# A change to a kernel

A Trainium2 kernel in Tile for eight cores. Each change is traced through the code before it is run; then its result is given, and at the end why.

## The inputs

From the reference program:

~~~python
kernel_name = 'mk_seq_postln_d1_jaxref_r4_e78b05'
~~~

The reference program's inputs, by name, type and shape, before any split over the cores:

~~~text
L0_attn_x: bfloat16 [2, 4096, 256]
L0_attn_w_q: bfloat16 [256, 256]
L0_attn_w_k: bfloat16 [256, 256]
L0_attn_w_v: bfloat16 [256, 256]
L0_attn_g_q: bfloat16 [16]
L0_attn_g_k: bfloat16 [16]
L0_attn_w_o: bfloat16 [256, 256]
L0_attn_b_o: bfloat16 [256]
L0_attn_gamma: bfloat16 [256]
L0_attn_beta: bfloat16 [256]
L0_ffn_w_gate: bfloat16 [704, 256]
L0_ffn_w_up: bfloat16 [704, 256]
L0_ffn_w_down: bfloat16 [256, 704]
~~~

## The kernel

This version passes the check below.

~~~python
import concourse.bass as bass
from concourse import mybir
from contextlib import ExitStack
F = mybir.dt.float32
B = mybir.dt.bfloat16
H = mybir.dt.float16
I32 = mybir.dt.int32
ACTF = mybir.ActivationFunctionType
ALU = mybir.AluOpType
AX = mybir.AxisListType
ET = mybir.EngineType
SHARP = 15.0
THR = 0.27
NT = 32
SLACK = 0.6
WARM = 0.62
DUTY = 1150.0
MAGIC = 1.5 * 2.0**22
CHUNKS = ((0, 512), (512, 256), (768, 128), (896, 128))
SEGS = ((0,), (1,), (2,), (3,), (4, 5), (6, 7))
class Sched:
    def __init__(self):
        self.now = 0.0
        self.free = dict(dve=0.0, pool=0.0, pe=0.0, act=0.0)
        self.pm = 0.0
        self.holder = None
        self.credit = 0.0
        self.tasks = []
        self.limit = dict(proj=2, quant=2)
    def add(self, gen, kind=None, gate=None):
        t = [gen, 0.0, None, kind, gate]
        t[2] = next(gen)
        self.tasks.append(t)
        return t
    def live(self):
        seen = {}
        for t in list(self.tasks):
            if t[4] and not t[4]():
                continue
            seen[t[3]] = seen.get(t[3], 0) + 1
            if seen[t[3]] <= self.limit.get(t[3], 1):
                yield t
    def blocked(self, t):
        return t[2][1] in (1, 2) and self.holder is not None
    def _issue(self, t):
        chain, flag = t[2]
        start = max(self.now, t[1])
        if flag in (1, 2):
            start = max(start, self.pm)
        for e, c in chain:
            if e == "pe":
                self.credit += c * 1100.0
                c *= WARM
            start = max(start, self.free[e]) + c
            self.free[e] = start
            start += 0.12
        if flag in (1, 3):
            self.pm = start
        if flag == 2:
            self.holder = t
        if flag == 3:
            self.holder = None
        t[1] = start
        try:
            t[2] = next(t[0])
        except StopIteration:
            self.tasks.remove(t)
            print('DBG done', t[0].__name__, round(self.now,1), round(t[1],1), flush=True)
    def step(self, dt, pe):
        self.free["pe"] = max(self.free["pe"], self.now) + pe
        n = 0
        progress = True
        while progress and n < 6:
            progress = False
            for t in self.live():
                if self.blocked(t):
                    continue
                chain, flag = t[2]
                first = chain[0][0] if chain else None
                ready = t[1]
                if flag in (1, 2):
                    ready = max(ready, self.pm)
                if first == "pe":
                    if ready > self.free["pe"] + 0.05:
                        continue
                    if self.free["pe"] + chain[0][1] * WARM > self.now + dt + SLACK:
                        continue
                    if any(self.free[e] > self.now + 1.6 for e, _ in chain[1:]):
                        continue
                elif first is not None:
                    if ready > max(self.now, self.free[first]) + 0.2 or self.free[first] > self.now + 1.2:
                        continue
                self._issue(t)
                n += 1
                progress = True
                break
        self.now += dt
    def force(self, t):
        print('DBG force', round(self.now,1), t[0].__name__, t[0].gi_frame.f_lineno, 'ready', round(t[1],1), t[2], {k:round(v,1) for k,v in self.free.items()}, flush=True)
        if self.blocked(t):
            t = self.holder
        self.now = max(self.now, t[1], self.pm if t[2][1] in (1, 2) else 0.0)
        self._issue(t)
    def drain(self, until=None):
        while self.tasks and (until is None or until in self.tasks):
            best = None
            for t in self.live():
                if self.blocked(t):
                    continue
                r = max(t[1], self.pm if t[2][1] in (1, 2) else 0.0, self.now)
                if best is None or r < best[0] - 1e-9:
                    best = (r, t)
            self.now = max(self.now, best[0])
            self._issue(best[1])
def input_shard_spec():
    return {"L0_attn_x": ("core_a", None, None)}
def kernel(tc, ins, outs):
    nc = tc.nc
    out = outs[0]
    V, S, G, T = nc.vector, nc.scalar, nc.gpsimd, nc.tensor
    with ExitStack() as es:
        cp = es.enter_context(tc.sbuf_pool(name="const", bufs=1))
        wk = es.enter_context(tc.sbuf_pool(name="work", bufs=2))
        mp = es.enter_context(tc.sbuf_pool(name="mod", bufs=5))
        psS = es.enter_context(tc.psum_pool(name="psS", bufs=2))
        psA = es.enter_context(tc.psum_pool(name="psA", bufs=1))
        psM = es.enter_context(tc.psum_pool(name="psM", bufs=1))
        es.enter_context(tc.manual_schedule(engines={ET.PE, ET.Activation, ET.DVE, ET.Pool, ET.SP}))
        xs = ins["L0_attn_x"][0, :, :]
        xb = cp.tile([128, NT, 256], B, name="xb", tag="big")
        xTh = [cp.tile([128, 2, 2048], B, name=f"xT{i}", tag=f"xT{i}") for i in range(2)]
        xo = cp.tile([128, 8, 256], B, name="xo")
        xoT = cp.tile([128, 2, 1024], B, name="xoT")
        wraw = cp.tile([128, 3, 2, 256], B, name="wraw")
        gam = cp.tile([128, 2], B, name="gam")
        bet = cp.tile([128, 2], B, name="bet")
        grow = cp.tile([128, 2, 16], B, name="grow")
        bo = cp.tile([128, 256], B, name="bo")
        wo = cp.tile([128, 4, 256], B, name="wo")
        pre = cp.tile([128, 1], F, name="pre")
        def load_xb(b, eng):
            rows = xs[512 * b : 512 * b + 512, :]
            eng.dma_start(out=xb[:, 4 * b : 4 * b + 4, :], in_=rows.rearrange("(t p) d -> p t d", p=128))
        def load_xT(b, eng):
            for k in range(2):
                o = 512 * (b % 4)
                eng.dma_start_transpose(out=xTh[b // 4][:, k, o : o + 512], in_=xs[512 * b : 512 * b + 512, 128 * k : 128 * k + 128])
        def xT(b):
            return xTh[b // 4][:, :, 512 * (b % 4) : 512 * (b % 4) + 512]
        def load_w(i, n, eng):
            eng.dma_start(out=wraw[:, i], in_=ins["L0_attn_w_" + n][:, :].rearrange("(k p) n -> p k n", p=128))
        def load_xo(q0, nq, eng):
            rows = xs[bass.ds((pid % 4) * 1024 + q0, nq), :]
            eng.dma_start(out=xo[:, q0 // 128 : (q0 + nq) // 128, :], in_=rows.rearrange("(t p) d -> p t d", p=128))
        def load_xoT(q0, nq, eng):
            for k in range(2):
                eng.dma_start_transpose(out=xoT[:, k, q0 : q0 + nq], in_=xs[bass.ds((pid % 4) * 1024 + q0, nq), 128 * k : 128 * k + 128])
        G.dma_start(out=gam[:], in_=ins["L0_attn_gamma"][:].rearrange("(k p) -> p k", p=128))
        G.dma_start(out=bet[:], in_=ins["L0_attn_beta"][:].rearrange("(k p) -> p k", p=128))
        load_xb(0, S)
        load_w(1, "k", S)
        load_xT(0, S)
        pid = nc.sync.partition_id()
        load_xo(*CHUNKS[0], nc.sync)
        load_w(0, "q", nc.sync)
        load_xoT(*CHUNKS[0], nc.sync)
        load_w(2, "v", nc.sync)
        for i, n in enumerate(("q", "k")):
            nc.sync.dma_start(out=grow[:, i, :], in_=ins["L0_attn_g_" + n][:].unsqueeze(0).to_broadcast((128, 16)))
        wkeep = wraw[:, 0].rearrange("p k n -> p (k n)")
        for b in range(1, 8):
            load_xb(b, nc.sync)
            load_xT(b, nc.sync)
        wov = ins["L0_attn_w_o"][:, :].rearrange("(b j e d) n -> j d b e n", b=2, j=4, e=2, d=16)
        for c in CHUNKS[1:]:
            load_xo(*c, nc.sync)
            load_xoT(*c, nc.sync)
        nc.sync.dma_start(out=bo[:], in_=ins["L0_attn_b_o"][:].unsqueeze(0).to_broadcast((128, 256)))
        idb = cp.tile([128, 128], B, name="idb")
        idh = cp.tile([128, 128], H, name="idh")
        idf = cp.tile([128, 128], F, name="idf")
        bm = cp.tile([128, 8], F, name="bm")
        mk = cp.tile([128, 2], F, name="mk")
        gamf = cp.tile([128, 2], F, name="gamf")
        wqk = cp.tile([128, 2, 2, 256], B, name="wqk")
        betb = cp.tile([128, 2, 128], B, name="betb")
        bias = cp.tile([128, 2, 256], B, name="bias")
        Gk = cp.tile([128, 8], H, name="Gk")
        Gq = cp.tile([128, 2, 4, 32], H, name="Gq")
        Vp = cp.tile([128, NT, 2, 144], B, name="Vp")
        V.memset(pre[:], 0.0)
        S.activation(pre[:], pre[:], ACTF.Sigmoid)
        G.memset(idf[:], 0.0)
        G.affine_select(out=idf[:], in_=idf[:], compare_op=ALU.not_equal, fill=1.0, base=0, pattern=[[-1, 128]], channel_multiplier=1)
        V.tensor_copy(idb[:], idf[:])
        V.tensor_copy(idh[:], idf[:])
        cb = cp.tile([128, 2, 256], F, name="cb", tag="fa")
        Cg = cp.tile([128, 2, 256], B, name="Cg")
        G.memset(cb[:], -1.0 / 256)
        for k in range(2):
            G.affine_select(out=cb[:, k, :], in_=cb[:, k, :], compare_op=ALU.not_equal, fill=255.0 / 256, base=128 * k, pattern=[[-1, 256]], channel_multiplier=1)
        G.tensor_copy(gamf[:], gam[:])
        for k in range(2):
            G.tensor_scalar(Cg[:, k, :], cb[:, k, :], gamf[:, k : k + 1], 0.0, ALU.mult, ALU.add)
        for k in range(2):
            G.tensor_copy(betb[:, k, :], bet[:, k : k + 1].to_broadcast((128, 128)))
        G.memset(bm[:], 1.0)
        G.affine_select(out=bm[:], in_=bm[:], compare_op=ALU.is_ge, fill=0.0, base=0, pattern=[[-16, 8]], channel_multiplier=1)
        G.affine_select(out=bm[:], in_=bm[:], compare_op=ALU.is_ge, fill=0.0, base=15, pattern=[[16, 8]], channel_multiplier=-1)
        def late_memsets():
            G.memset(Vp[:, :, :, 128:144], 0.0)
            G.memset(wo[:], 0.0)
            for j in range(4):
                for b in range(2):
                    nc.sync.dma_start(out=wo[32 * j : 32 * j + 16, 2 * b : 2 * b + 2, :], in_=wov[j, :, b])
        def consts2():
            m16 = cp.tile([128, 16], F, name="m16")
            gqf = cp.tile([128, 2], F, name="gqf")
            g1 = cp.tile([128, 2, 16], F, name="g1")
            gqm = cp.tile([128, 8], F, name="gqm")
            def pool_part():
                G.tensor_scalar(gqm[:], bm[:], gqf[:, 0:1], 0.0, ALU.mult, ALU.add)
                for e in range(2):
                    src = gqm[:].rearrange("p (j e) -> p j e", e=2)[:, :, e : e + 1]
                    G.tensor_copy(Gq[:, e], src.to_broadcast((128, 4, 32)))
            return [
                lambda: V.tensor_reduce(mk[:, 0:1], bm[:].rearrange("p (j e) -> p j e", e=2)[:, :, 0], axis=AX.X, op=ALU.add),
                lambda: V.tensor_reduce(mk[:, 1:2], bm[:].rearrange("p (j e) -> p j e", e=2)[:, :, 1], axis=AX.X, op=ALU.add),
                lambda: V.tensor_reduce(m16[:], idf[:].rearrange("p (h d) -> p d h", h=8), axis=AX.X, op=ALU.add),
                lambda: V.tensor_tensor(g1[:], grow[:], m16[:].unsqueeze(1).to_broadcast((128, 2, 16)), ALU.mult),
                lambda: V.tensor_reduce(gqf[:], g1[:], axis=AX.X, op=ALU.add),
                lambda: V.tensor_scalar(Gk[:], bm[:], gqf[:, 1:2], None, ALU.mult),
                pool_part,
            ]
        kT = cp.tile([128, 2, 4096], H, name="kT")
        qm = cp.tile([128, 2, 2, 1024], H, name="qm")
        gq = cp.tile([128, 4, 1024], B, name="gq")
        wgT = cp.tile([128, 2, 2, 704], B, name="wgT")
        wdT = cp.tile([128, 6, 256], B, name="wdT")
        late = {}
        def rsqrt_ops(dst, src, n, tag):
            t1 = wk.tile([128, n], F, name="rs1", tag="rs1" + tag)
            t2 = wk.tile([128, n], F, name="rs2", tag="rs2" + tag)
            ops = [
                lambda: V.tensor_scalar(t1[:].bitcast(I32), src.bitcast(I32), 1, None, ALU.logical_shift_right),
                lambda: V.tensor_scalar(t1[:].bitcast(I32), t1[:].bitcast(I32), -1.0, float(0x5F1FFFF9), ALU.mult, ALU.add),
            ]
            for it, (c0, c1) in enumerate(((-0.703952253, 1.68191391), (-0.5, 1.5))):
                ops += [
                    lambda: V.tensor_tensor(t2[:], t1[:], t1[:], ALU.mult),
                    lambda c0=c0: V.scalar_tensor_tensor(t2[:], t2[:], c0, src, ALU.mult, ALU.mult),
                    lambda c1=c1, it=it: V.scalar_tensor_tensor(dst if it == 1 else t1[:], t2[:], c1, t1[:], ALU.add, ALU.mult),
                ]
            return ops
        def rsqrt(*a):
            for op in rsqrt_ops(*a):
                op()
        def sigma_ops(mv, n, tag, sig, fl):
            ve = wk.tile([128, n], F, name="ve", tag="ve" + tag)
            rs = wk.tile([128, n], F, name="rstd", tag="rstd" + tag)
            return (
                [lambda: V.tensor_scalar(ve[:], mv[:, :, 1], 1e-5, None, ALU.add)]
                + rsqrt_ops(rs[:], ve[:], n, "ln" + tag)
                + [lambda: V.tensor_tensor(sig, ve[:], rs[:], ALU.mult), lambda: V.tensor_scalar(fl, ve[:], 1e-24, None, ALU.mult)]
            )
        def ln_stats(src, n, tag):
            st = wk.tile([128, n, 6], F, name="st", tag="st" + tag)
            mv = wk.tile([128, n, 2], F, name="mv", tag="mv" + tag)
            for i in range(n):
                V.bn_stats(st[:, i, :], src[i])
            for i in range(n):
                V.bn_aggr(mv[:, i, :], st[:, i, :])
            return mv
        def ln_rstd(mv, n, tag):
            ve = wk.tile([128, n], F, name="ve", tag="ve" + tag)
            V.tensor_scalar(ve[:], mv[:, :, 1], 1e-5, None, ALU.add)
            rs = wk.tile([128, n], F, name="rstd", tag="rstd" + tag)
            rsqrt(rs[:], ve[:], n, "ln" + tag)
            return rs
        def quant(dst, src, ng):
            n = ng * 16
            am = wk.tile([128, ng], F, name="am", tag="am")
            sc = wk.tile([128, ng], F, name="scl", tag="scl")
            inv = wk.tile([128, ng], F, name="inv", tag="inv")
            a = wk.tile([128, n], F, name="qa", tag="qa")
            p = wk.tile([128, n], F, name="qp", tag="qp")
            g3 = lambda ap: ap.rearrange("p (g k) -> p g k", k=16)
            u = n / 960.0
            yield [("dve", 2 * u + 0.4 + ng * 0.0084)], 0
            V.tensor_reduce(am[:], g3(src), axis=AX.X, op=ALU.max, apply_absolute_value=True)
            V.tensor_scalar(sc[:], am[:], (1.0 + 2.0**-22) / 6.0, 1e-12, ALU.mult, ALU.max)
            V.reciprocal(inv[:], sc[:])
            V.tensor_tensor(g3(a[:]), g3(src), inv[:].unsqueeze(2).to_broadcast((128, ng, 16)), ALU.mult)
            yield [("dve", 2 * u + 0.3)], 0
            V.tensor_scalar(p[:].bitcast(I32), a[:].bitcast(I32), 0x7F800000, None, ALU.bitwise_and)
            V.tensor_scalar(p[:], p[:], 1.0, MAGIC, ALU.max, ALU.mult)
            V.tensor_tensor(a[:], a[:], p[:], ALU.add)
            yield [("dve", 2 * u + 0.2)], 0
            V.tensor_tensor(a[:], a[:], p[:], ALU.subtract)
            V.tensor_tensor(g3(dst), g3(a[:]), sc[:].unsqueeze(2).to_broadcast((128, ng, 16)), ALU.mult)
        done = set()
        c2 = lambda ap: ap.rearrange("p a t c -> p (a t c)")
        hd = lambda ap: ap.rearrange("p a t (h d) -> p (a t h) d", d=16)
        def sigma(sf, src, nt):
            yield [("dve", 0.45 * nt)], 0
            mv = ln_stats([src[:, i, :] for i in range(nt)], nt, "p")
            yield [("dve", 2.0)], 0
            for op in sigma_ops(mv, nt, "p", sf[:, 0, :nt], sf[:, 1, :nt]):
                op()
        def norm2(kh, parts, nt):
            kb = wk.tile([128, 2, nt, 128], F, name="kb", tag="kb")
            h = (nt + 1) // 2
            for pi, (xT, sf, w, b) in enumerate(parts):
                cs = slice(128 * b, 128 * b + 128)
                for lo, hi in ((0, h), (h, nt)) if nt > 1 else ((0, 1),):
                    fin = hi == nt
                    yield [("pe", 0.214 * (hi - lo) + 0.05)] + ([("dve", 0.05 + 0.2 * nt)] if fin else []), (3 if nt > 1 else 1) if fin else 2
                    if lo == 0:
                        pk = psM.tile([128, 4, 128], F, name="pk", tag="pm")
                    for i in range(lo, hi):
                        for k in range(2):
                            T.matmul(pk[:, i, :], lhsT=xT[:, k, 128 * i : 128 * i + 128], rhs=wqk[:, w, k, cs], start=(k == 0), stop=(k == 1))
                for i in range(nt):
                    V.scalar_tensor_tensor(kb[:, pi, i, :], bias[:, w, cs], sf[:, 0, i : i + 1], pk[:, i, :], ALU.mult, ALU.add)
            sq = wk.tile([128, 2, nt, 128], F, name="sq", tag="sq", bufs=1)
            yield [("pool", 0.2 + 0.56 * nt)], 0
            G.tensor_tensor(c2(sq[:]), c2(kb[:]), c2(kb[:]), ALU.mult)
            yield from unit(kh, kb, sq, [p[1] for p in parts], nt)
        def unit(kh, kb, sq, sfs, nt):
            n2 = wk.tile([128, 64], F, name="n2", tag="n2")
            rn = wk.tile([128, 64], F, name="rn", tag="rn")
            nh = 16 * nt
            yield [("dve", 0.1 + 0.27 * nt)], 0
            V.tensor_reduce(n2[:, :nh], hd(sq[:]), axis=AX.X, op=ALU.add)
            yield [("dve", 1.9)], 0
            norm_floor(n2, sfs, nt)
            rsqrt(rn[:, :nh], n2[:, :nh], nh, "n")
            yield [("pool", 0.2 + 0.56 * nt)], 0
            G.tensor_tensor(hd(kh[:]), hd(kb[:]), rn[:, :nh].unsqueeze(2).to_broadcast((128, nh, 16)), ALU.mult)
        def norm_floor(n2, sfs, nt):
            for pi, sf in enumerate(sfs):
                v = n2[:, 8 * nt * pi : 8 * nt * pi + 8 * nt].rearrange("p (t h) -> p t h", h=8)
                V.tensor_tensor(v, v, sf[:, 1, :nt].unsqueeze(2).to_broadcast((128, nt, 8)), ALU.max)
        def put(kh, pi, nt, is_q, tok0, b):
            n = 128 * nt
            yield [("pe", 0.107 * nt + 0.05), ("dve", (0.25 + 0.28 * nt) if is_q else (0.12 + 0.07 * nt))], 1
            pt = psM.tile([128, 512], H, name="pt", tag="pm")
            for i in range(nt):
                T.transpose(pt[:, 128 * i : 128 * i + 128], kh[:, pi, i, :], idh[:])
            if is_q:
                for e in range(2):
                    V.tensor_scalar(qm[:, b, e, tok0 : tok0 + n], pt[:, :n], mk[:, e : e + 1], None, ALU.mult)
                done.add(("q", tok0, b))
            else:
                V.tensor_copy(kT[:, b, tok0 : tok0 + n], pt[:, :n])
        def vpart(xT, b, t0):
            nt = 4
            cs = slice(128 * b, 128 * b + 128)
            yield [("pe", 0.2), ("act", 0.2), ("dve", 0.1)], 1
            pg = psM.tile([128, 4, 8], F, name="pg", tag="pm")
            for i in range(nt):
                T.matmul(pg[:, i, :], lhsT=kT[:, b, 128 * (t0 + i) : 128 * (t0 + i) + 128], rhs=Gk[:], start=True, stop=True)
            gk = wk.tile([128, 4, 8], F, name="gk", tag="gk")
            S.activation(gk[:], pg[:], ACTF.Sigmoid)
            V.tensor_scalar(gk[:], gk[:], 0.75, 0.25, ALU.mult, ALU.add)
            for lo, hi in ((0, 2), (2, 4)):
                yield [("pe", 0.48)] + ([("dve", 0.68)] if lo else []), 3 if lo else 2
                if lo == 0:
                    pv = psM.tile([128, 4, 128], F, name="pv", tag="pm")
                for i in range(lo, hi):
                    for k in range(2):
                        T.matmul(pv[:, i, :], lhsT=xT[:, k, 128 * i : 128 * i + 128], rhs=wraw[:, 2, k, cs], start=(k == 0), stop=(k == 1))
            vmul(t0, b, pv, gk)
        def vmul(t0, b, pv, gk):
            V.tensor_tensor(
                Vp[:, t0 : t0 + 4, b, 0:128].rearrange("p t (h d) -> p t h d", d=16),
                pv[:].rearrange("p t (h d) -> p t h d", d=16),
                gk[:].unsqueeze(3).to_broadcast((128, 4, 8, 16)),
                ALU.mult,
            )
            done.add((t0 // 4, b))
        def projk(blk):
            src = xb[:, 4 * blk : 4 * blk + 4, :]
            sf = wk.tile([128, 2, 4], F, name="sf", tag="sf")
            yield from sigma(sf, src, 4)
            kh = wk.tile([128, 2, 4, 128], H, name="kh", tag="kh")
            yield from norm2(kh, [(xT(blk), sf, 1, 0), (xT(blk), sf, 1, 1)], 4)
            for b in range(2):
                yield from put(kh, b, 4, False, 512 * blk, b)
                yield from vpart(xT(blk), b, 4 * blk)
        def projq(q0, nq):
            nt = nq // 128
            sf = wk.tile([128, 2, 4], F, name="sf", tag="sf")
            yield from sigma(sf, xo[:, q0 // 128 : q0 // 128 + nt, :], nt)
            kh = wk.tile([128, 2, nt, 128], H, name="kh", tag="kh")
            x_ = xoT[:, :, q0 : q0 + nq]
            yield from norm2(kh, [(x_, sf, 0, 0), (x_, sf, 0, 1)], nt)
            for b in range(2):
                yield from put(kh, b, nt, True, q0, b)
            yield from gateq(q0, nq)
        def second(xTs, sfs, kb, sq):
            kh = wk.tile([128, 2, 4, 128], H, name="kh", tag="kh")
            yield from unit(kh, kb, sq, sfs, 4)
            yield from put(kh, 0, 4, False, 0, 1)
            yield from put(kh, 1, 4, True, 0, 1)
            yield from vpart(xTs[0], 1, 0)
        def gateq(q0, nq):
            for b in range(2):
                for e in range(2):
                    yield [("pe", 0.45), ("act", 0.5), ("dve", 0.4)], 1
                    pg = psM.tile([128, 512], F, name="pgq", tag="pm")
                    T.matmul(pg[:, :nq], lhsT=Gq[:, e].rearrange("p j d -> p (j d)"), rhs=qm[:, b, e, q0 : q0 + nq], start=True, stop=True)
                    sg = wk.tile([128, 512], F, name="sg", tag="sg", bufs=1)
                    S.activation(sg[:, :nq], pg[:, :nq], ACTF.Sigmoid)
                    V.tensor_scalar(gq[:, 2 * b + e, q0 : q0 + nq], sg[:, :nq], 0.75, 0.25, ALU.mult, ALU.add)
            done.add(("gq", q0))
        def startup():
            A = psS.tile([128, 3, 512], F, name="ps", tag="ps")
            Bt = psS.tile([128, 3, 512], F, name="ps", tag="ps")
            pm = psM.tile([128, 512], F, name="pm", tag="pm")
            pv = psA.tile([128, 4, 128], F, name="acc", tag="acc")
            src = [xb[:, 0:4, :], xo[:, 0:4, :]]
            xTs = [xT(0), xoT[:, :, 0:512]]
            sfs = [wk.tile([128, 2, 4], F, name="sf", tag="sf") for _ in range(2)]
            for a in range(2):
                pw = (A, Bt)[a][:, 2, :].rearrange("p (k n) -> p k n", k=2)
                for ko in range(2):
                    for k in range(2):
                        T.matmul(pw[:, ko, :], lhsT=Cg[:, k, 128 * ko : 128 * ko + 128], rhs=wraw[:, 1 - a, k, :], start=(k == 0), stop=(k == 1))
                S.activation(wqk[:, 1 - a], pw, ACTF.Copy)
            for i in (1, 0):
                for k in range(2):
                    T.matmul(pm[:, 256 * i : 256 * i + 256], lhsT=betb[:, k, :], rhs=wraw[:, i, k, :], start=(k == 0), stop=(k == 1))
            S.activation(bias[:], pm[:].rearrange("p (i n) -> p i n", i=2), ACTF.Copy)
            mvk = ln_stats([src[0][:, i, :] for i in range(4)], 4, "s")
            st = wk.tile([128, 4, 6], F, name="st", tag="stq")
            mvq = wk.tile([128, 4, 2], F, name="mv", tag="mvq")
            ok = sigma_ops(mvk, 4, "s", sfs[0][:, 0], sfs[0][:, 1])
            oq = sigma_ops(mvq, 4, "p", sfs[1][:, 0], sfs[1][:, 1])
            other = [lambda i=i: V.bn_stats(st[:, i, :], src[1][:, i, :]) for i in range(4)]
            other += [lambda i=i: V.bn_aggr(mvq[:, i, :], st[:, i, :]) for i in range(4)]
            while ok or other:
                if ok:
                    ok.pop(0)()
                if other:
                    other.pop(0)()
            diag = wk.tile([128, 8, 128], B, name="diag", tag="h")
            for i in range(4):
                G.tensor_scalar(diag[:, i, :], idb[:], sfs[0][:, 0, i : i + 1], 0.0, ALU.mult, ALU.add)
            c2ops = consts2()
            for op in oq:
                op()
                if c2ops:
                    c2ops.pop(0)()
            for i in range(4):
                G.tensor_scalar(diag[:, 4 + i, :], idb[:], sfs[1][:, 0, i : i + 1], 0.0, ALU.mult, ALU.add)
            for op in c2ops:
                op()
            late_memsets()
            sq = wk.tile([128, 2, 4, 128], F, name="sq", tag="sq", bufs=1)
            kh = wk.tile([128, 2, 4, 128], H, name="kh", tag="kh")
            n2 = wk.tile([128, 64], F, name="n2", tag="n2")
            rn = wk.tile([128, 64], F, name="rn", tag="rn")
            nops = []
            for a in range(2):
                w = 1 - a
                pk = A[:, a, :].rearrange("p (t c) -> p t c", c=128)
                for i in range(4):
                    for k in range(2):
                        T.matmul(pk[:, i, :], lhsT=xTs[a][:, k, 128 * i : 128 * i + 128], rhs=wqk[:, w, k, 0:128], start=(i == 0 and k == 0), stop=False)
                for i in range(4):
                    T.matmul(pk[:, i, :], lhsT=diag[:, 4 * a + i, :], rhs=bias[:, w, 0:128], start=False, stop=(i == 3))
                S.activation(sq[:, a], pk, ACTF.Square)
                cs = slice(32 * a, 32 * a + 32)
                nops.append(
                    [
                        lambda a=a, cs=cs: V.tensor_reduce(n2[:, cs], sq[:, a].rearrange("p t (h d) -> p (t h) d", d=16), axis=AX.X, op=ALU.add),
                        lambda a=a, cs=cs: norm_floor(n2[:, cs], [sfs[a]], 4),
                    ]
                    + rsqrt_ops(rn[:, cs], n2[:, cs], 32, f"n{a}")
                    + [
                        lambda a=a, cs=cs: V.tensor_tensor(
                            kh[:, a].rearrange("p t (h d) -> p (t h) d", d=16),
                            A[:, a, :].rearrange("p (h d) -> p h d", d=16),
                            rn[:, cs].unsqueeze(2).to_broadcast((128, 32, 16)),
                            ALU.mult,
                        )
                    ]
                )
            for op in nops[0][:7]:
                op()
            nops[0] = nops[0][7:]
            while nops[0] or nops[1]:
                for o in nops:
                    if o:
                        o.pop(0)()
            kb2 = wk.tile([128, 2, 4, 128], F, name="kb", tag="kb")
            sq2 = wk.tile([128, 2, 4, 128], F, name="kb", tag="kb")
            for a in range(2):
                w = 1 - a
                pk = Bt[:, a, :].rearrange("p (t c) -> p t c", c=128)
                for i in range(4):
                    for k in range(2):
                        T.matmul(pk[:, i, :], lhsT=xTs[a][:, k, 128 * i : 128 * i + 128], rhs=wqk[:, w, k, 128:256], start=(i == 0 and k == 0), stop=False)
                for i in range(4):
                    T.matmul(pk[:, i, :], lhsT=diag[:, 4 * a + i, :], rhs=bias[:, w, 128:256], start=False, stop=(i == 3))
                S.activation(sq2[:, a], pk, ACTF.Square)
                S.activation(kb2[:, a], pk, ACTF.Copy)
            for i in range(4):
                for k in range(2):
                    T.matmul(pv[:, i, :], lhsT=xTs[0][:, k, 128 * i : 128 * i + 128], rhs=wraw[:, 2, k, 0:128], start=(k == 0), stop=(k == 1))
            for a in range(2):
                pt = (A, Bt)[a][:, 2, :].bitcast(H)
                for i in range(4):
                    T.transpose(pt[:, 128 * i : 128 * i + 128], kh[:, a, i, :], idh[:])
                if a == 0:
                    S.activation(kT[:, 0, 0:512], pt[:, 0:512], ACTF.Copy)
                else:
                    V.tensor_scalar(qm[:, 0, 0, 0:512], pt[:, 0:512], mk[:, 0:1], None, ALU.mult)
                    V.tensor_scalar(qm[:, 0, 1, 0:512], pt[:, 0:512], mk[:, 1:2], None, ALU.mult)
            pg = psM.tile([128, 4, 8], F, name="pg", tag="pm")
            for i in range(4):
                T.matmul(pg[:, i, :], lhsT=kT[:, 0, 128 * i : 128 * i + 128], rhs=Gk[:], start=True, stop=True)
            gk = wk.tile([128, 4, 8], F, name="gk", tag="gk")
            S.activation(gk[:], pg[:], ACTF.Sigmoid)
            V.tensor_scalar(gk[:], gk[:], 0.75, 0.25, ALU.mult, ALU.add)
            vmul(0, 0, pv, gk)
            done.add(("q", 0, 0))
            return xTs, sfs, kb2, sq2
        def weight_prep():
            yield [], 0
            wgr = cp.tile([128, 2, 6, 256], B, name="wgr", tag="xT0")
            G.memset(wgr[64:128, :, 5, :], 0.0)
            for i, n in enumerate(("gate", "up")):
                w = ins["L0_ffn_w_" + n]
                nc.sync.dma_start(out=wgr[:, i, 0:5, :], in_=w[0:640, :].rearrange("(t p) d -> p t d", p=128))
                nc.sync.dma_start(out=wgr[0:64, i, 5, :], in_=w[640:704, :])
            wgq = cp.tile([128, 2, 6, 256], B, name="wgq", tag="s6")
            for i in range(2):
                for t in range(0, 6, 2):
                    yield from quant(wgq[:, i, t : t + 2, :].rearrange("p t d -> p (t d)"), wgr[:, i, t : t + 2, :].rearrange("p t d -> p (t d)"), 32)
                for k in range(2):
                    yield [("pe", 0.7), ("dve", 0.6)], 1
                    pw = psM.tile([128, 768], B, name="pw", tag="pm")
                    for t in range(6):
                        T.transpose(pw[:, 128 * t : 128 * t + 128], wgq[:, i, t, 128 * k : 128 * k + 128], idb[:])
                    V.tensor_copy(wgT[:, i, k, :], pw[:, 0:704])
            done.add("wg")
        def weight_prep2():
            yield [], 0
            wd2 = cp.tile([128, 2, 2, 704], B, name="wd2", tag="xT1")
            wdr, wdq = wd2[:, 0], wd2[:, 1]
            nc.sync.dma_start(out=wdr, in_=ins["L0_ffn_w_down"][:, :].rearrange("(t p) d -> p t d", p=128))
            for t in range(2):
                yield from quant(wdq[:, t, 0:352], wdr[:, t, 0:352], 22)
                yield from quant(wdq[:, t, 352:704], wdr[:, t, 352:704], 22)
            for t in range(2):
                yield [("pe", 0.7), ("dve", 0.8)], 1
                pw = psM.tile([128, 6, 128], B, name="pw2", tag="pm")
                for i in range(6):
                    r = 128 if i < 5 else 64
                    T.transpose(pw[0:r, i, :], wdq[:, t, 128 * i : 128 * i + r], idb[:])
                V.tensor_copy(wdT[:, 0:5, 128 * t : 128 * t + 128], pw[:, 0:5, :])
                V.tensor_copy(wdT[0:64, 5, 128 * t : 128 * t + 128], pw[0:64, 5, :])
            done.add("wd")
        def ffn_tile(fz, q0, ti, yo, yi):
            for lo in (0, 2):
                yield [("pe", 0.48)] + ([("dve", 0.95)] if lo else []), 3 if lo else 2
                if lo == 0:
                    po = psM.tile([128, 256], F, name="po", tag="pm")
                for g in (lo, lo + 1):
                    T.matmul(po[:], lhsT=fz[:, g, 128 * ti : 128 * ti + 128], rhs=wo[:, g, :], start=(g == 0), stop=(g == 3))
            y = wk.tile([128, 256], F, name="y", tag="y")
            V.tensor_tensor(y[:], po[:], late["xr"][:, q0 // 128 + ti, :], ALU.add)
            mv = ln_stats([y[:]], 1, "a")
            yield [("dve", 1.8)], 0
            rs = ln_rstd(mv, 1, "a")
            x1 = wk.tile([128, 256], F, name="x1", tag="x1")
            V.tensor_scalar(x1[:], y[:], mv[:, 0, 0:1], rs[:, 0:1], ALU.subtract, ALU.mult)
            xq = wk.tile([128, 256], B, name="xq", tag="xq")
            yield from quant(xq[:], x1[:], 16)
            yield [("pe", 0.25), ("dve", 0.3)], 1
            px = psM.tile([128, 2, 128], B, name="pxq", tag="pm")
            for k in range(2):
                T.transpose(px[:, k, :], xq[:, 128 * k : 128 * k + 128], idb[:])
            xqT = wk.tile([128, 2, 128], B, name="xqT", tag="xqT")
            V.tensor_copy(xqT[:], px[:])
            h = wk.tile([128, 704], F, name="h", tag="h")
            for hf in range(2):
                fs = slice(352 * hf, 352 * hf + 352)
                yield [("pe", 0.6), ("act", 0.4), ("dve", 0.5)], 1
                pgt = psM.tile([128, 352], F, name="pgt", tag="pm")
                for k in range(2):
                    T.matmul(pgt[:], lhsT=xqT[:, k, :], rhs=wgT[:, 0, k, fs], start=(k == 0), stop=(k == 1))
                sg = wk.tile([128, 352], F, name="sgf", tag="sgf")
                S.activation(sg[:], pgt[:], ACTF.Sigmoid)
                V.tensor_tensor(sg[:], pgt[:], sg[:], ALU.mult)
                yield [("pe", 0.6), ("dve", 0.5)], 1
                put_ = psM.tile([128, 352], F, name="put", tag="pm")
                for k in range(2):
                    T.matmul(put_[:], lhsT=xqT[:, k, :], rhs=wgT[:, 1, k, fs], start=(k == 0), stop=(k == 1))
                V.tensor_tensor(h[:, fs], put_[:], sg[:], ALU.mult)
            hq = wk.tile([128, 704], B, name="hq", tag="hq")
            for hf in range(2):
                fs = slice(352 * hf, 352 * hf + 352)
                yield from quant(hq[:, fs], h[:, fs], 22)
            yield [("pe", 0.7), ("dve", 0.8)], 1
            ph = psM.tile([128, 6, 128], B, name="ph", tag="pm")
            for i in range(6):
                r = 128 if i < 5 else 64
                T.transpose(ph[0:r, i, :], hq[:, 128 * i : 128 * i + r], idb[:])
            hT = wk.tile([128, 6, 128], B, name="hT", tag="hT")
            V.tensor_copy(hT[:, 0:5, :], ph[:, 0:5, :])
            V.tensor_copy(hT[0:64, 5, :], ph[0:64, 5, :])
            for lo in (0, 2, 4):
                yield [("pe", 0.48)] + ([("dve", 0.95)] if lo == 4 else []), {0: 2, 2: 0, 4: 3}[lo]
                if lo == 0:
                    pd = psM.tile([128, 256], F, name="pd", tag="pm")
                for i in (lo, lo + 1):
                    r = 128 if i < 5 else 64
                    T.matmul(pd[:], lhsT=hT[0:r, i, :], rhs=wdT[0:r, i, :], start=(i == 0), stop=(i == 5))
            y2 = wk.tile([128, 256], F, name="y2", tag="y2")
            V.tensor_tensor(y2[:], pd[:], x1[:], ALU.add)
            mv = ln_stats([y2[:]], 1, "b")
            yield [("dve", 1.8)], 0
            rs = ln_rstd(mv, 1, "b")
            V.tensor_scalar(yo[:, yi, :], y2[:], mv[:, 0, 0:1], rs[:, 0:1], ALU.subtract, ALU.mult)
            late[q0] -= 1
            if late[q0] == 0:
                send(yo, q0, late["nt", q0])
        ov = out[:, :, :].rearrange("b (s n) d -> (b s) n d", s=4)
        def make_xr():
            xr = late["xr"] = cp.tile([128, 8, 256], F, name="xr", tag="fa")
            for i in range(8):
                yield [("pool", 0.65)], 0
                G.tensor_tensor(xr[:, i, :], xo[:, i, :], bo[:], ALU.add)
        def send(yo, q0, nt):
            every = cp.tile([128, 8, nt * 256], B, name=f"ev{q0}", tag="big")
            with tc.collective(replica_groups=[list(range(8))], shared_outs=[every[:]], sems=1) as cc:
                (recv,) = cc.sems
                cc.remote_dma_broadcast_einops(every[:], yo[:].rearrange("p t d -> p (t d)"), remote_sem=recv, repeat="R p f -> S p R f")
                cc.wait_inc(recv, 16, acquire=[every[:]])
            for r in range(8):
                nc.sync.dma_start(
                    out=ov[r, q0 : q0 + 128 * nt, :].rearrange("(t p) d -> p t d", p=128),
                    in_=every[:, r, :].rearrange("p (t d) -> p t d", d=256),
                )
        def post(fz, q0, nq):
            nt = nq // 128
            if q0 == 0:
                sc.add(make_xr(), "quant")
            yo = cp.tile([128, nt, 256], B, name=f"yo{q0}")
            late[q0] = late["nt", q0] = nt
            for ti in range(nt):
                sc.add(ffn_tile(fz, q0, ti, yo, ti), "quant", lambda: "wg" in done and "wd" in done)
        sc = Sched()
        first = startup()
        need = {}
        t2 = sc.add(second(*first), "proj")
        need[(0, 1)] = need[("q", 0, 1)] = t2
        for b in range(1, 8):
            need[(b, 0)] = need[(b, 1)] = sc.add(projk(b), "proj")
        sc.add(gateq(*CHUNKS[0]), "gate")
        for q0, nq in CHUNKS[1:]:
            need[("q", q0, 0)] = need[("q", q0, 1)] = need[("gq", q0)] = sc.add(projq(q0, nq), "proj")
        sc.add(weight_prep(), "wprep", lambda: all((b, 1) in done for b in range(4)))
        sc.add(weight_prep2(), "wprep", lambda: all((b, 1) in done for b in range(8)))
        quads = []
        state = dict(i=0, ready=0.0, acc=None)
        def require(key):
            while key not in done and key in need:
                assert need[key] in sc.tasks, key
                sc.force(need[key])
        def value_quad():
            q = quads[0]
            if q["last"] > state["i"] - 2 and not q.get("flush"):
                return False
            if q["first"]:
                if state["ready"] > sc.now and not q.get("flush"):
                    return False
                state["acc"] = psA.tile([128, 512], F, name="acc", tag="acc")
            acc = state["acc"]
            quads.pop(0)
            nq, b, e, ts = q["nq"], q["g"] // 2, q["g"] % 2, q["ts"]
            for u, t in enumerate(ts):
                for j in range(4):
                    m, sl = q["m"][j]
                    T.matmul(acc[32 * j : 32 * j + 32, :nq], lhsT=Vp[:, t, b, 32 * j + 16 * e : 32 * j + 16 * e + 32], rhs=m[:, sl, nq * u : nq * u + nq], start=(q["first"] and u == 0), stop=(q["end"] and u == len(ts) - 1))
            if q["end"]:
                q["evac"](acc)
                sc.free["dve"] = max(sc.free["dve"], sc.now + 1.2) + 0.65
                state["ready"] = sc.free["dve"] + 0.2
            return True
        def run(units, w):
            for q, j in units:
                require(("q", q["q0"], q["g"] // 2))
                for t in q["ts"]:
                    require((t // 4, q["g"] // 2))
            nu = len(units)
            ps = psS.tile([128, 3, 512], F, name="ps", tag="ps")
            dum = 0
            while sc.credit < 0 and dum < 2:
                T.matmul(ps[:, 0, :], lhsT=idb[:], rhs=wkeep, start=True, stop=True)
                dum += 1
                sc.credit += 512
            for u in range(len(units[0][0]["ts"])):
                for sl, (q, j) in enumerate(units):
                    nq, q0, b, e, t = q["nq"], q["q0"], q["g"] // 2, q["g"] % 2, q["ts"][u]
                    T.matmul(ps[:, sl, nq * u : nq * u + nq], lhsT=kT[32 * j : 32 * j + 32, b, 128 * t : 128 * t + 128], rhs=qm[32 * j : 32 * j + 32, b, e, q0 : q0 + nq], start=True, stop=True)
            m = mp.tile([128, 3, 512], B, name="m", tag="m")
            S.activation(m[:, :nu, :w], ps[:, :nu, :w], ACTF.Sigmoid, bias=-2.0 * SHARP * THR, scale=2.0 * SHARP)
            for sl, (q, j) in enumerate(units):
                q["m"].append((m, sl))
                q["last"] = state["i"]
                if j == 3:
                    quads.append(q)
            pe = 0.06 + w / 1950.0 + 0.265 * dum
            sc.credit += nu * w / 4
            for _ in range(2):
                if quads and value_quad():
                    pe += 0.06 + w / 1950.0
                    sc.credit += w
                else:
                    break
            state["i"] += 1
            dt = 0.052 + nu * w / 1200.0
            sc.credit = min(sc.credit - DUTY * dt, 700.0)
            sc.step(dt, pe)
        for ci, (q0, nq) in enumerate(CHUNKS):
            fz = cp.tile([128, 4, nq], B, name=f"fz{q0}", tag=f"fz{ci}")
            per = 512 // nq if nq <= 256 else 1
            if ci == 0:
                fa = cp.tile([128, 4, 512], F, name="fa", tag="fa")
                parts = [[4 * b + i for b in bl for i in range(4)] for bl in SEGS]
            else:
                parts = [list(range(NT))]
            def evac(acc, g, first, final, ci=ci, q0=q0, nq=nq, fz=fz):
                if ci == 0:
                    if first:
                        V.tensor_copy(fa[:, g, :], acc[:])
                    else:
                        V.tensor_tensor(fa[:, g, :], acc[:], fa[:, g, :], ALU.add)
                    if final:
                        require(("gq", q0))
                        G.tensor_tensor(fz[:, g, :], fa[:, g, :], gq[:, g, q0 : q0 + nq], ALU.mult)
                else:
                    require(("gq", q0))
                    V.tensor_tensor(fz[:, g, :], acc[:, :nq], gq[:, g, q0 : q0 + nq], ALU.mult)
                if final and g == 3:
                    post(fz, q0, nq)
            units = []
            for pi, tl in enumerate(parts):
                for g in range(4):
                    for s0 in range(0, len(tl), per):
                        q = dict(q0=q0, nq=nq, g=g, ts=tl[s0 : s0 + per], m=[], first=s0 == 0, end=s0 + per >= len(tl))
                        q["evac"] = lambda acc, g=g, f=pi == 0, l=pi == len(parts) - 1, ev=evac: ev(acc, g, f, l)
                        for j in range(4):
                            units.append((q, j))
                            if len(units) == 3:
                                run(units, nq * per)
                                units = []
            if units:
                run(units, nq * per)
        print('DBG stream end', sc.now, [(t[3], t[0].__name__, round(t[1],1)) for t in sc.tasks], flush=True)
        while quads:
            quads[0]["flush"] = True
            value_quad()
        sc.drain()
~~~

## The check

Each version is built for the chip and then run in the instruction-level simulator with its race detector on. The run must end, and the outputs must be finite and agree with the reference within bounds. A version can fail by a data race, a semaphore race, a deadlock, NaN or inf, wrong values, a read of memory that it has not written, or a refusal by the build. The simulator fills memory that was never written with NaN and refuses most reads of bytes that still belong to an earlier tile. Tile gives a tile its slot at its first write; tiles of one tag take their slots in the order in which the code first writes them, while other ready work may be reordered; a deadlock over slots is found when the kernel is built. The race detector takes semaphore waits and drains, with what follows from them, as order. Queue order serves between TensorE's matmuls and transposes, except in the row-tile case below; on another engine it does not order a compute instruction's write after an earlier compute instruction's read, whatever the distance. It also counts as data races, when nothing orders them, two engines on one PSUM bank and 32-partition quadrant, reads included; two matmuls from different row tiles of one tiling mode into one bank and quadrant; and two Pool instructions in which different Q7 cores both read or both write the same 16 partitions, the cores being counted from each operand's start partition. A wait on an engine's compute instruction covers its earlier compute instructions. Most reads of SBUF or PSUM bytes last written under another tensor's name are refused, padding included.

## Change 1, to the kernel above

~~~diff
--- before.py
+++ after.py
@@ -68,33 +68,37 @@
             print('DBG done', t[0].__name__, round(self.now,1), round(t[1],1), flush=True)
     def step(self, dt, pe):
         self.free["pe"] = max(self.free["pe"], self.now) + pe
+        self._fill(dt, False, 0.9)
+        self._fill(dt, True, 0.0)
+        self._fill(dt, False, 1.5)
+        self.now += dt
+    def _fill(self, dt, pe, look):
         n = 0
         progress = True
         while progress and n < 6:
             progress = False
             for t in self.live():
-                if self.blocked(t):
-                    continue
                 chain, flag = t[2]
                 first = chain[0][0] if chain else None
+                if self.blocked(t) or (first == "pe") != pe:
+                    continue
                 ready = t[1]
                 if flag in (1, 2):
                     ready = max(ready, self.pm)
-                if first == "pe":
+                if pe:
                     if ready > self.free["pe"] + 0.05:
                         continue
                     if self.free["pe"] + chain[0][1] * WARM > self.now + dt + SLACK:
                         continue
-                    if any(self.free[e] > self.now + 1.6 for e, _ in chain[1:]):
+                    if any(self.free[e] > self.now + 2.0 for e, _ in chain[1:]):
                         continue
                 elif first is not None:
-                    if ready > max(self.now, self.free[first]) + 0.2 or self.free[first] > self.now + 1.2:
+                    if ready > max(self.now, self.free[first]) + 0.2 or self.free[first] > self.now + look:
                         continue
                 self._issue(t)
                 n += 1
                 progress = True
                 break
-        self.now += dt
     def force(self, t):
         print('DBG force', round(self.now,1), t[0].__name__, t[0].gi_frame.f_lineno, 'ready', round(t[1],1), t[2], {k:round(v,1) for k,v in self.free.items()}, flush=True)
         if self.blocked(t):
~~~

### Trace

1. The diff, in order.
 - `step` now calls `_fill` three times: non-PE tasks with look 0.9, PE tasks, then non-PE tasks with look 1.5. `now += dt` moves to its end.
 - `_fill` holds the old loop, with the filter `(first == "pe") != pe`.
 - The PE bound on chained engines goes from 1.6 to 2.0, and the non-PE bound from 1.2 to `look`.
 - No tile, bank, semaphore, tag or shape changes. Only the order in which task sections are emitted changes, so read-before-write order between tasks is what moves.

2. Which task pairs rely on emission order alone? `sc.add(gateq(*CHUNKS[0]), "gate")` has no gate function. Its third section (b=1, e=0) reads `rhs=qm[:, b, e, q0 : q0 + nq]`. `startup` writes only `qm[:, 0, 0, 0:512]` and `qm[:, 0, 1, 0:512]`. The b=1 half comes from `second`: `put(kh, 1, 4, True, 0, 1)`. Question: can the third gate section now be emitted before that put?

3. Starting state: now=0 and all engines free. `second` waits at dve 1.18, then dve 1.9, pool 2.44, put k, put q. `projk(1)` waits at dve 1.8. Each run traced below has three units of w=512, so dt = 0.052+1536/1200 = 1.332. The base PE time is 0.3226, plus 0.265 per dummy and 0.3226 per value quad.

4. Old code for comparison. In step 1, `second` takes dve to 1.18, which is under 1.2, so its 1.9 section follows and takes dve to 3.20. The gate then fails `> now + 1.6`. In steps 2 to 5 dve stays above the bound (3.20, 5.00, 7.12, 7.12), so the gate emits nothing. At about 6.66 `second`'s put k goes first. The DVE backlog had kept the gate behind.

5. New code, step 1 (now 0).
 - Fill 1: dve 1.18. This exceeds 0.9, so the 1.9 section does not follow.
 - PE fill: 1.18 is under 2.0, so gate section 1 is emitted: pe 0.602, act 1.222, dve 1.742, pm and gate ready 1.862.
 - Fill 3: 1.742 exceeds 1.5, so nothing.
 - Credit is 384-1531.8+495 = -652.8.

6. Step 2 (now 1.332). Two dummies; pe is 2.185. Fill 1: 1.742 is under 2.232, so `second`'s 1.9 section goes: dve 3.642, ready 3.762. The gate is refused because 3.642 exceeds 3.332. Credit -776.6.

7. Step 3 (now 2.664). Two dummies; pe is 3.517. Fill 1: dve 3.642 exceeds 3.564, so nothing. Gate section 2 passes: pe 3.796, act 4.416, dve 4.936, pm and ready 5.056. Credit -405.4.

8. Step 4 (now 3.996). One dummy and one value quad; pe is 4.906. `second`'s pool section goes: 3.996+2.44 = 6.436, put ready 6.556. Gate section 3 is refused, since 5.056 exceeds 4.956. Fill 3: dve 4.936 is under 5.496, so `projk(1)` takes it to 6.736. Credit -529.2.

9. Step 5 (now 5.328). Two dummies and one quad: pe = 5.328+1.1751 = 6.5031. `second`'s put k needs 6.556 <= 6.5531 and misses narrowly. Gate section 3 has ready 5.056; 6.782 is under 7.26; dve 6.736 is under 7.328. It is emitted: the matmul on `qm[:, 1, 0, 0:512]`. `second` has emitted neither put, so nothing has written those bytes.

10. Does `require` close it? Run 5 covers units 12 to 14, all with g of 0 or 1, so b=0. `("q", 0, 1)` is first required when g=2 begins at unit 32, in run 11. Tile orders a read after earlier writers only; a writer emitted later becomes a write after this read. The order therefore leaves the read on empty bytes.

11. What the read gives: `qm` has its own tag and no earlier tile in its slot, so the fill value is NaN. The matmul sums over all 128 partitions, `pg` becomes NaN, and the Sigmoid and `tensor_scalar` carry it into `gq[:, 2, 0:512]`. That multiplies into `fz` and reaches the output.

12. Other places. `sq` has one slot, but the older proj task comes first in `live()` and is emitted first, so its reduce precedes the younger one's. The `blocked` test still guards the held `pm` bank.

13. Forecast: the first fault met is gate section 3 reading unwritten `qm` in the fifth step, fixed by the emitted order rather than by timing. It should surface as NaN at that matmul. The label could also be an unwritten read, but the NaN fill makes non-finite values the likelier report.

Verdict before the run: it produces NaN or inf (chance of passing: 6 in 100).

### Result

The version read memory that it had not written, or went out of bounds.

~~~text
concourse.bass_interp.WorkerFailure: Worker process crashed during simulation: 1 (exit code 1), 2 (exit code 1), 3 (exit code 1), 4 (exit code 1), 5 (exit code 1), 6 (exit code 1), 7 (exit code 1), 8 (exit code 1)
Worker 1 raised RuntimeError: Attempt to read data for sbuf tensor qm_210 (id: 33) accessed memory that's uninitialized
(The other workers' errors are in this exception's `raised`, and on stderr.)
~~~

## Trying a fix

Step 9 found it: the uninitialized `qm_210` (id: 33), reported by Worker 1, is the b=1 half gate section 3 reads. The ungated `gateq` must wait for `("q", 0, 1)`. Chunk 0's `gq` and `ffn_tile`'s `xr` likewise rely on timing alone, so both get explicit order.

~~~diff
--- before.py
+++ after.py
@@ -639,4 +639,5 @@
                 yield [("pool", 0.65)], 0
                 G.tensor_tensor(xr[:, i, :], xo[:, i, :], bo[:], ALU.add)
+            done.add("xr")
         def send(yo, q0, nt):
             every = cp.tile([128, 8, nt * 256], B, name=f"ev{q0}", tag="big")
@@ -657,5 +658,5 @@
             late[q0] = late["nt", q0] = nt
             for ti in range(nt):
-                sc.add(ffn_tile(fz, q0, ti, yo, ti), "quant", lambda: "wg" in done and "wd" in done)
+                sc.add(ffn_tile(fz, q0, ti, yo, ti), "quant", lambda: "wg" in done and "wd" in done and "xr" in done)
         sc = Sched()
         first = startup()
@@ -665,5 +666,5 @@
         for b in range(1, 8):
             need[(b, 0)] = need[(b, 1)] = sc.add(projk(b), "proj")
-        sc.add(gateq(*CHUNKS[0]), "gate")
+        need[("gq", 0)] = sc.add(gateq(*CHUNKS[0]), "gate", lambda: ("q", 0, 1) in done)
         for q0, nq in CHUNKS[1:]:
             need[("q", q0, 0)] = need[("q", q0, 1)] = need[("gq", q0)] = sc.add(projq(q0, nq), "proj")
~~~

`put` adds `("q", 0, 1)` only after emitting both `qm` writes, so every gate section follows them. The `need` entry forces the gates before chunk 0's final evacuation, long after run 11 required that key. `make_xr` stays live, so its gate always opens. No tile or slot count changes. The remaining risk is a different order among projection tasks hitting a one-slot tag such as `sq`; older tasks still go first, so a pass is likelier. Chance of passing: 77 in 100.

The patched version passed the check.

The run confirms that the patched version passes; it was not run on a chip. The patch cures the fault. Its lambda also holds the two b=0 gate sections, which read only the half of `qm` that `startup` has already written. The `need` entry and the `xr` condition were not tested alone, so neither is proven needed; the `xr` condition holds every `ffn_tile` back until all eight slices of `xr` are emitted, though each tile reads one. "older tasks still go first" is false: `live()` yields them first, but a task that is not ready is skipped.

## Why change 1 failed

The rule comes from the code and the language: a read waits only for writers emitted before it. The rule's instance here: `sc.add(gateq(*CHUNKS[0]), "gate")` has no condition; before the change, in steps 1 to 5, DVE's backlog against the `1.6` bound kept the gate behind, and at about 6.66 `second`, which stands earlier in `live()`, went first. The score matmuls in `run` read `qm` only behind `require`. On a chip (not run) the matmul would take whatever those bytes hold, so those gates could be wrong; the program itself lacks the order.

The trace in hindsight. The forecast of failure, its place and its cause were right; the form in which it shows was not. Step 9 decided it, and its numbers hold, as do those of steps 3 to 8.

Step 1's "Only the order in which task sections are emitted changes" is false: `_issue` adds to `credit`, from which `run` picks its dummy matmuls, so their number moves too. In the fourth step the new code emits one, as step 8 finds, where the old code emits two. This does not touch the fault.

Step 11, "`pg` becomes NaN", and step 13, "It should surface as NaN at that matmul" and "non-finite values the likelier report", are false: the simulator refused the read, so no NaN was carried on.

Step 12's "the older proj task comes first in `live()` and is emitted first" is not shown: `live()` yields it first, but a task that is not ready is skipped. The patched version keeps that code and passed, which settles only its own schedule.

To carry over. When a change alters the emission order of a cost-model scheduler, list each task that reads bytes another task writes, and check that something other than the modelled times, such as plain program order, a gate condition or a `require`, keeps the writer's section emitted first.
